# A change to a kernel

A Trainium2 kernel in raw Bass. Each change is traced through the code before it is run; then its result is given, and at the end why.

## The inputs

From the reference program:

~~~python
kernel_name = 'mk_xattn_seq_d1_seqx_r2_7c8501'
~~~

The reference program's inputs, by name, type and shape:

~~~text
x: float32 [8, 512, 1024]
ctx_2048: float32 [8, 512, 1024]
mask_Bx1x2048_bf1: bool [8, 1, 1024]
L0_xattn_Wq: float32 [512, 512]
L0_xattn_bq: float32 [512]
L0_xattn_Wk: float32 [512, 512]
L0_xattn_bk: float32 [512]
L0_xattn_Wv: float32 [512, 512]
L0_xattn_bv: float32 [512]
~~~

## The kernel

This version passes the check below. Parts that the changes do not touch are left out, as marked.

~~~python
from contextlib import ExitStack
import concourse.bass as bass
from concourse import mybir
F32 = mybir.dt.float32
F32R = mybir.dt.float32r
U8 = mybir.dt.uint8
ALU = mybir.AluOpType
ACT = mybir.ActivationFunctionType
AX_X = mybir.AxisListType.X
AX_XY = mybir.AxisListType.XY
P = 128
EPS = 1e-5
MASKED = 2.0 ** 127
def wait(eng, sem, value):
    if isinstance(value, int) and value <= 0:
        return
    eng.wait_ge(sem, value)
def settled_wait(eng, sem, value):
    wait(eng, sem, value)
    if not isinstance(value, int):
        eng.nop(nofuse=True)
class Maxima:
    HD = 32
    GH = P // HD
    QH = 512
    MASK_ROW, MAX_ROW, ROWS = 3 * HD, 3 * HD + 1, 3 * HD + 3
    JOBS = 16
    SUM_PAIR = 0
    HI, LO, MAX, HALVES = 0, 8, 16, 32
    def __init__(self, nc, ctx, T, scratch):
        GH = self.GH
        self.KT = T // P
        self.scratch = scratch
        self.nc = nc
        def sb(name, shape, dt):
            return ctx.enter_context(nc.sbuf_tensor(name, shape, dt))
        def psum(name, shape):
            return ctx.enter_context(nc.psum_tensor(name, shape, F32))
        def sem(name):
            return ctx.enter_context(nc.semaphore(name))
        self.q_sb = sb("q_sb", [P, GH, T], F32R)
        self.k_sb = sb("k_sb", [P, GH, T], F32R)
# ... lines 43 to 48 stand in the diff
        self.qk_in = [sem(f"qk_in{i}") for i in range(GH)]
        self.maxrow_in = [sem(f"maxrow_in{i}") for i in range(GH)]
        self.max_ready = sem("max_ready")
        self.max_taken = sem("max_taken")
        self.maxima_clear = sem("maxima_clear")
        self.parts_done = sem("parts_done")
# ... lines 55 to 60 stand in the diff
        pool.memset(self.q_sb[self.MASK_ROW:self.ROWS, :, :].bitcast(F32), 1.0).then_inc(self.ones_done, 1)
        pool.wait_ge(self.ones_done, 2)
        pool.memset(self.ones[:, :], 1.0).then_inc(self.ones_done, 1)
        pool.memset(self.maxima[:, :], 0.0).then_inc(self.maxima_clear, 1)
    def load_qk(self, sp, g, j):
        GH, HD = self.GH, self.HD
        q_hi, q_lo, k_hi, k_lo, v_t, mask_f, mask_b = self.scratch
        gg, s = g + j // GH, j % GH
        rows = bass.ds(gg * P + s * HD, HD)
        wait(sp, self.score_ready, self.JOBS * (4 * g + j - GH + 1))
        for part, (q_src, k_src) in enumerate(((q_hi, k_hi), (q_hi, k_lo), (q_lo, k_hi))):
            at = slice(part * HD, (part + 1) * HD)
            sp.dma_start(self.q_sb[at, s, :].bitcast(F32), q_src[rows, :]).then_inc(self.qk_in[s], 16)
            sp.dma_start(self.k_sb[at, s, :].bitcast(F32), k_src[rows, :]).then_inc(self.qk_in[s], 16)
        sp.dma_start(self.k_sb[self.MASK_ROW:self.MASK_ROW + 1, s, :].bitcast(F32),
                     mask_b[bass.ds(gg, 1), :]).then_inc(self.qk_in[s], 16)
    def load_maxrow(self, sp, g, j):
        s = j % self.GH
        sp.wait_ge(self.rows_done, 4 * g + j + 1)
        for b in range(P // self.HD):
            to = self.q_sb[self.MAX_ROW:self.ROWS, s, :].bitcast(F32).rearrange("a (n b c) -> a n b c", b=P // self.HD,
                                                                               c=self.HD)
            sp.dma_start(to[:, :, b, :], self.turned[b * self.HD:b * self.HD + 2 * self.KT, :]
                         ).then_inc(self.maxrow_in[s], 16)
    def max_job(self, pe, g, j, n):
# ... lines 86 to 88 left out
        wait(pe, self.max_taken, self.JOBS * head + n - 3)
        t, half = n // 2, n % 2
        cols = slice(half * self.QH, (half + 1) * self.QH)
        pe.matmul(self.qk_max[:, (t + 1) % 2, half, :], self.q_sb[0:self.MAX_ROW, s, t * P:(t + 1) * P],
                  self.k_sb[0:self.MAX_ROW, s, cols], start=True, stop=True).then_inc(self.max_ready, 1)
    def take_max(self, dve, g, j, n):
        head = 4 * g + j
        dve.wait_ge(self.max_ready, self.JOBS * head + n + 1)
        if n == 0:
            wait(dve, self.rows_done, head)
# ... lines 99 to 101 left out
    def take_rows(self, dve, g, j):
        head, KT = 4 * g + j, self.KT
        dve.wait_ge(self.max_taken, self.JOBS * (head + 1))
        halves = self.maxima[:, self.HALVES:self.HALVES + 2 * KT].rearrange("p (n o) -> p n o", o=2)
        dve.tensor_reduce(self.maxima[:, self.MAX:self.MAX + KT], halves, AX_X, ALU.max).then_inc(self.parts_done, 1)
        dve.tensor_reduce(self.maxima[:, self.HI:self.HI + KT].bitcast(F32R),
# ... lines 108 to 110 left out
        with self.nc.allow_low_precision(reason="the low part of a float32r pair"):
            dve.tensor_reduce(self.maxima[:, self.LO:self.LO + KT].bitcast(F32R),
                              self.maxima[:, 0:self.HD].rearrange("p (t n) -> p n t", n=KT)[:, :, 0:3:2],
                              AX_X, ALU.add, negate=True).then_inc(self.parts_done, 1)
        dve.wait_ge(self.parts_done, 3 * head + 3)
        if not (isinstance(head, int) and head == 0):
            last = j - 1
            dve.wait_ge(self.maxrow_in[last % self.GH], 64 * (g + last // self.GH + 1))
        dve.transpose(self.turned[:, :], self.maxima[:, 0:self.HD]).then_inc(self.rows_done, 1)
# ... lines 120 to 123 left out
def before_in_bank(i):
    at = i - 1
    while bank_of(at % TILES_PER_GROUP) != bank_of(i):
        at -= 1
    return at
def project(nc, x, kv, mask, wqT, bq, wkT, bk, wvT, bv, scratch, norm_ab, mx):
    B, C, T = x.shape
    CT = C // P
    TT = T // P
    HALF = 512
    NH = T // HALF
    HD = 32
    HEADS = C // HD
# ... lines 137 to 143 stand in the diff
        def sb(name, shape, dt):
            return ctx.enter_context(nc.sbuf_tensor(name, shape, dt))
        def sem(name):
            return ctx.enter_context(nc.semaphore(name))
        w_hi = sb("w_hi", [P, 3, CT, C], F32R)
        w_lo = sb("w_lo", [P, 3, CT, C], F32R)
        raw = sb("raw", [P, 4, T], F32)
        in_hi = sb("in_hi", [P, 2 * CT, T], F32R)
# ... lines 152 to 158 stand in the diff
        bqk = sb("bqk", [P, 2, CT], F32)
        bv_sb = sb("bv_sb", [P, C], F32)
        sum4 = sb("sum4", [P, CT], F32)
        sq4 = sb("sq4", [P, CT], F32)
        sums = sb("sums", [P, B * CT], F32)
        sqs = sb("sqs", [P, B * CT], F32)
        nval = sb("nval", [P, B], F32)
        rn = sb("rn", [P, B], F32)
        mean = sb("mean", [P, B * CT], F32)
# ... lines 168 to 178 stand in the diff
        raw_in = [sem(f"raw_in{i}") for i in range(4)]
        mask_in = sem("mask_in")
        hi_done = sem("hi_done")
        lo_done = sem("lo_done")
        mask_done = sem("mask_done")
        maskrow_done = sem("maskrow_done")
        nval_done = sem("nval_done")
        xm_done = sem("xm_done")
        sq_done = sem("sq_done")
        stat_done = sem("stat_done")
        mm_done = sem("mm_done")
# ... lines 190 to 196 stand in the diff
        block = ctx.enter_context(nc.Block())
        def over_batches(eng, body):
            body(0, first=True)
            with eng.Fori(1, B - 1) as b:
                body(b)
            body(B - 1, last=True)
        @block.sync
# ... lines 204 to 209 stand in the diff
            def load_kv(b, r):
                settled_wait(sp, lo_done, 8 * b + 1 + r)
                sp.wait_ge(xm_done, 4 * b + 1 + r)
                sp.dma_start(raw[:, r, :], channels(kv, b, r)).then_inc(raw_in[r], 16)
            def channels(src, b, r):
                if isinstance(b, int):
                    return src[b, r * P:(r + 1) * P, :]
                return src[bass.ds(b, 1), r * P:(r + 1) * P, :].rearrange("a p t -> (a p) t")
            def load_mask(b):
                settled_wait(sp, mask_done, b)
                row = mask[b] if isinstance(b, int) else mask[bass.ds(b, 1)].rearrange("a o t -> (a o) t")
                sp.dma_start(mask_u8[:, :], row.broadcast_to([P, T])).then_inc(mask_in, 16)
            def store_masks(b):
                sp.wait_ge(maskrow_done, b + 1)
                for g in range(CT):
                    sp.dma_start(mask_f[bass.ds(b * CT + g, 1), :], mask_sb[0:1, :]).then_inc(mask_stored, 16)
                    sp.dma_start(mask_b[bass.ds(b * CT + g, 1), :],
                                 mask_row.bitcast(F32)).then_inc(mask_stored, 16)
            def store(b, n, o):
                sp.wait_ge(evac_done, TPB * b + TILES * n + 2 * o + 2)
                rows = bass.ds(b * C + o * P, P)
                hi, lo = ((q_hi, q_lo), (k_hi, k_lo))[n]
                sp.dma_start(hi[rows, :], out_hi[:, o % 2, :].bitcast(F32)).then_inc(stored[o % 2], 16)
                sp.dma_start(lo[rows, :], out_lo[:, o % 2, :].bitcast(F32)).then_inc(stored[o % 2], 16)
            def store_v(b, part):
                sp.wait_ge(evac_done, TPB * b + 2 * TILES + (part + 1) * TT // 2)
                tiles = slice(part * TT // 2, (part + 1) * TT // 2)
                for g in range(CT):
# ... lines 238 to 247 stand in the diff
            load_w(1, wkT)
            load_w(2, wvT)
            def body(b, first=False, last=False):
                if last:
                    for s in stored:
                        sp.wait_ge(s, 4 * 32)
                    sp.wait_ge(mask_stored, B * CT * 32)
                    mx.load_qk(sp, 0, 0)
                for o in range(CT):
                    if first and o < 2:
                        load_kv(b, 2 * o)
                        load_kv(b, 2 * o + 1)
                    if first and o == 2:
                        store_masks(0)
                    if not last and o == 2:
                        load_mask(b + 1)
                    if not last and o == 3:
                        for r in range(CT):
                            load_x(b + 1, r)
                    store(b, 0, o)
                    if last and o < 2:
                        mx.load_qk(sp, 0, o + 1)
                for o in range(CT):
                    if not last and o == 3:
                        store_masks(b + 1)
                    store(b, 1, o)
                if last:
                    mx.load_maxrow(sp, 0, 0)
                else:
                    for r in range(CT):
                        load_kv(b + 1, r)
                for part in range(2):
                    store_v(b, part)
# ... lines 281 to 299 stand in the diff
                if r == 0:
                    wait(act, stat_done, 2 * b)
                act.activation(xm[:, :], xm[:, :], ACT.Square, accum_out=sq4[:, r:r + 1]).then_inc(sq_done, 1)
            def evacuate_hi(b, n, i):
                o, half = i // NH, i % NH
                t = TILES * n + i
                act.wait_ge(mm_done, TPB * b + t + 1)
                if half == 0:
# ... lines 308 to 317 stand in the diff
                    if first and 1 <= i <= CT:
                        square(0, i - 1)
                    if first and i == CT - 1:
                        weight_hi(1)
                    if first and i in (CT, CT + 1):
                        part_hi(0, 4, 2 * (i - CT))
                        part_hi(0, 4, 2 * (i - CT) + 1)
                    if not first and i < CT:
# ... lines 326 to 335 stand in the diff
                else:
                    for r in range(CT):
                        square(b + 1, r)
# ... lines 339 to 353 stand in the diff
                dve.tensor_reduce(nval[:, bass.ds(b, 1)], mask_sb[:, :], AX_X, ALU.add).then_inc(nval_done, 1)
            def part_lo(b, first, r):
                dve.wait_ge(hi_done, 8 * b + first + r + 1)
                wait(dve, mm_done, TPB * b - TPB + TILES if first == 0 else TPB * b)
                dve.tensor_tensor(in_lo[:, first + r, :], raw[:, r, :], in_hi[:, first + r, :].bitcast(F32),
                                  ALU.subtract).then_inc(lo_done, 1)
            def times_mask(b, r):
                settled_wait(dve, sq_done, 4 * b + r)
                if r == 0:
                    wait(dve, stat_done, 2 * b)
                wait(dve, mask_done, b + 1)
                dve.tensor_tensor_reduce(xm[:, :], raw[:, r, :], mask_sb[:, :], 1.0, 0.0, ALU.mult,
                                         ALU.add, sum4[:, r:r + 1]).then_inc(xm_done, 1)
            def keep_sums(b):
                dve.wait_ge(xm_done, 4 * b + 4)
                dve.tensor_copy(sums[:, bass.ds(b * CT, CT)], sum4[:, :]).then_inc(stat_done, 1)
                settled_wait(dve, sq_done, 4 * b + 4)
                dve.tensor_copy(sqs[:, bass.ds(b * CT, CT)], sq4[:, :]).then_inc(stat_done, 1)
            def evacuate_lo(b, n, i):
                o, half = i // NH, i % NH
                t = TILES * n + i
                dve.wait_ge(outhi_done, 2 * TILES * b + t + 1)
                if half == 0:
                    wait(dve, stored[o % 2], 32 * (4 * b + 2 * n + o // 2))
                cols = slice(half * HALF, (half + 1) * HALF)
                dve.scalar_tensor_tensor(out_lo[:, o % 2, cols], ps[t % BANKS][:, :], bqk[:, n, o:o + 1],
                                         out_hi[:, o % 2, cols].bitcast(F32), ALU.add,
                                         ALU.subtract).then_inc(evac_done, 1)
            def evacuate_v(b, i):
                t = 2 * TILES + i
                settled_wait(dve, mm_done, TPB * b + t + 1)
                wait(dve, v_stored, 32 * CT * b)
                dve.tensor_tensor(v_sb[:, :, i, :], ps[t % BANKS][:, :].rearrange("p (h d) -> p h d", d=HD),
                                  bv_sb[:, :].rearrange("p (h d) -> p h d", d=HD),
                                  ALU.add).then_inc(evac_done, 1)
            def norm():
                dve.wait_ge(stat_done, 2 * B)
                dve.wait_ge(nval_done, B)
                dve.reciprocal(rn[:, :], nval[:, :]).then_inc(chain, 1)
                dve.wait_ge(chain, 1)
                by_batch = rn[:, :].rearrange("p (b o) -> p b o", o=1).broadcast_to([P, B, CT])
# ... lines 395 to 401 left out
                dve.tensor_tensor(sqs[:, :], var[:, :], mean2[:, :], ALU.subtract).then_inc(root, 1)
# ... lines 403 to 408 left out
                                         ALU.mult).then_inc(chain, 1)
                dve.wait_ge(chain, 7)
            def first_heads(t):
                if t == MAX0:
                    dve.wait_ge(mx.maxima_clear, 1)
                if MAX0 <= t < MAX0 + mx.KT:
                    for n in (2 * (t - MAX0), 2 * (t - MAX0) + 1):
                        mx.take_max(dve, 0, 0, n)
                if t == ROWS0:
                    mx.take_rows(dve, 0, 0)
                if t == ROWS1:
                    mx.take_rows(dve, 0, 1)
                if MAX1 <= t < MAX1 + mx.KT:
# ... lines 422 to 431 stand in the diff
                    evacuate_lo(b, 0, i)
                    if first and i < CT:
                        times_mask(0, i)
                    if first and i == CT - 1:
                        weight_lo(1)
                    if first and i in (CT, CT + 1):
                        part_lo(0, 4, 2 * (i - CT))
                        part_lo(0, 4, 2 * (i - CT) + 1)
                    if not first and i < CT:
                        part_lo(b, 4, i)
                    if last:
                        first_heads(i)
                if first:
# ... lines 445 to 451 stand in the diff
                    if not last and i == CT:
                        take_mask(b + 1)
                    if last:
                        first_heads(TILES + i)
                for i in range(TT):
                    evacuate_v(b, i)
                    if not last and i < CT:
                        times_mask(b + 1, i)
                    if not last and i == CT:
                        keep_sums(b + 1)
                    if last:
                        first_heads(2 * TILES + i)
                    if last and i == CT:
# ... lines 465 to 467 left out
        def _(pe):
            def products(b, t, pairs):
                wait(pe, evac_done, TPB * b + t - BANKS + 1)
                for n, (lhsT, rhs) in enumerate(pairs):
                    mm = pe.matmul(ps[t % BANKS][:, :], lhsT, rhs, start=(n == 0), stop=(n == len(pairs) - 1))
                mm.then_inc(mm_done, 1)
            def parts(a_hi, a_lo, b_hi, b_lo):
                return [(a_hi, b_hi), (a_hi, b_lo), (a_lo, b_hi)]
            def first_heads(t):
                if t == MAX0:
                    pe.wait_ge(mx.ones_done, 3)
                if MAX0 <= t < MAX0 + mx.KT:
                    for n in (2 * (t - MAX0), 2 * (t - MAX0) + 1):
                        mx.max_job(pe, 0, 0, n)
                if MAX1 <= t < MAX1 + mx.KT:
                    for n in (2 * (t - MAX1), 2 * (t - MAX1) + 1):
# ... lines 484 to 493 stand in the diff
                        for c in range(CT):
                            pairs += parts(w_hi[:, n, c, out], w_lo[:, n, c, out],
                                           in_hi[:, 4 * n + c, cols], in_lo[:, 4 * n + c, cols])
                        products(b, TILES * n + i, pairs)
# ... lines 498 to 504 stand in the diff
                    for c in range(CT):
                        pairs += parts(in_hi[:, 4 + c, rows], in_lo[:, 4 + c, rows],
                                       w_hi[:, 2, c, :], w_lo[:, 2, c, :])
                    products(b, 2 * TILES + i, pairs)
                    if last:
                        first_heads(2 * TILES + i)
            over_batches(pe, body)
def attend(nc, x, out, scratch, sum_rows, recip_rows, norm_ab, mx):
    B, C, T = x.shape
    HD, GH, QH, JOBS, ROWS = mx.HD, mx.GH, mx.QH, mx.JOBS, mx.ROWS
    NG = B * C // P
    KT = T // P
    TILES = ((0, 1, 2, 3), (4, 5, 6, 7))
    PHASES = len(TILES)
    SCALE = float(HD) ** -0.5
    assert GH == 4 and KT == 8 and T == 2 * QH and JOBS == 2 * KT
# ... lines 521 to 523 left out
    with ExitStack() as ctx:
        def sb(name, shape, dt):
            return ctx.enter_context(nc.sbuf_tensor(name, shape, dt))
        def psum(name, shape):
            return ctx.enter_context(nc.psum_tensor(name, shape, F32))
        def sem(name):
            return ctx.enter_context(nc.semaphore(name))
        v_sb = sb("v_sb_", [P, GH, KT * HD], F32)
        vv_sb = sb("vv_sb", [P, GH, KT, 2 * HD], F32)
        probs = sb("probs", [P, 2, KT, T], F32)
# ... lines 534 to 549 left out
        table = sb("table", [P, 1], F32)
        recip_c = sb("recip_c", [P, T // HD], F32)
        score = psum("score", [P, 3, QH])
        q_sb, k_sb, qk_max, pv, ones = mx.q_sb, mx.k_sb, mx.qk_max, mx.pv, mx.ones
        max_taken, score_ready, pv_taken, maxrow_in = mx.max_taken, mx.score_ready, mx.pv_taken, mx.maxrow_in
# ... lines 555 to 577 left out
        table_back = sem("table_back")
# ... lines 579 to 605 left out
        HEADS = GH * NG
# ... lines 607 to 614 left out
        def exists(f):
            return not isinstance(f, int) or f >= 0
# ... lines 617 to 625 left out
        def halves():
            return [slice(h * QH, (h + 1) * QH) for h in range(2)]
        @block.sync
        def _(sp):
            def load_v(g, j):
                gg, s = g + j // GH, j % GH
                wait(sp, vsq_ready, 2 * (4 * g + j - GH + 1))
                sp.dma_start(v_sb[:, s, :], v_t[bass.ds(gg * P, P), s * KT * HD:(s + 1) * KT * HD]
                             ).then_inc(v_in[s], 16)
            def regroup(f):
                wait(sp, scaled, 2 * f)
                for j in range(GH):
                    settled_wait(sp, pv_taken, 4 * f + j + 1)
                    for n, cols in enumerate(halves()):
                        for dst, at in ((mean_raw, 2 * n), (sq_raw, 2 * n + 1)):
                            sp.dma_start(dst[j * HD:(j + 1) * HD, cols], pv_sb[at * HD:(at + 1) * HD, j, :]
                                         ).then_inc(regrouped[j], 16)
            def sums_to_queries(f):
                sp.wait_ge(sums_taken, 2 * f + 2)
                sp.dma_start(sum_rows[bass.ds(f * GH, GH), :], sum_sb[0:P:HD, :]).then_inc(sums_stored, 16)
                sp.wait_ge(sums_stored, 16 * (f + 1))
                wait(sp, recipm_done, f)
# ... lines 648 to 651 left out
            def recip_to_channels(f):
# ... lines 653 to 655 left out
                settled_wait(sp, recip_stored, 16 * (f + 1))
                wait(sp, scaled, 2 * f)
                for h in range(GH):
                    sp.dma_start(recip[h * HD:(h + 1) * HD, :],
                                 recip_rows[bass.ds(f * GH + h, 1), :].broadcast_to([HD, T])
                                 ).then_inc(recip_in, 16)
            def load_x(f):
                wait(sp, out_stored, 16 * f)
                sp.dma_start(x_sb, x_rows[bass.ds(f * P, P), :]).then_inc(x_in, 16)
            def load_last():
                sp.wait_ge(score_ready, TILES_PER_GROUP * LAST + 2 * KT)
                sp.dma_start(mask_last, mask_f[LAST:LAST + 1, :].broadcast_to([P, T])).then_inc(mask_last_in, 16)
                sp.wait_ge(first_added, 2 * (4 * LAST + ALONE + 1))
                sp.wait_ge(pv_done, PHASES * (4 * LAST + ALONE + 1))
                sp.dma_start(x_last, x_rows[LAST * P:(LAST + 1) * P, :]).then_inc(x_last_in, 16)
            def store_last(half):
                cols = halves()[half]
                sp.wait_ge(last_out, half + 1)
                sp.dma_start(out_rows[LAST * P:(LAST + 1) * P, cols], x_last[:, cols]).then_inc(last_stored, 16)
# ... lines 675 to 680 stand in the diff
                for j in range(GH):
                    if has_head(g, j + 1):
                        mx.load_maxrow(sp, g, j + 1)
                    if has_head(g, j + 3):
                        mx.load_qk(sp, g, j + 3)
                        load_v(g, j + 3)
                    if j == 0 and exists(g - 1):
                        regroup(g - 1)
                    if j == 1 and exists(g - 1):
                        sums_to_queries(g - 1)
                    if j == 2 and exists(g - 1):
                        recip_to_channels(g - 1)
                    if j == 3 and exists(g - 2):
                        store_out(g - 2)
                    if j == 3 and exists(g - 1):
                        load_x(g - 1)
# ... lines 697 to 706 left out
        def _(pe):
            def scores(g, j, kt, half):
                if kt == 0 and half == 0:
                    pe.wait_ge(maxrow_in[j], 64 * (g + 1))
                i = 2 * KT * j + 2 * kt + half
                n = i % TILES_PER_PHASE
                if is_last(g) and j >= ALONE:
                    if n == 3:
                        pe.wait_ge(max_taken, JOBS * HEADS)
                    pe.wait_ge(probs_ready, TILES_PER_GROUP * g + (i - 5 if n == 7 else i - n))
                else:
                    wait(pe, probs_ready, TILES_PER_GROUP * g + before_in_bank(i) + 1)
                pe.matmul(score_at(g, j, i), k_sb[0:ROWS, j, kt * P:(kt + 1) * P],
                          q_sb[0:ROWS, j, halves()[half]], start=True, stop=True).then_inc(score_ready, 1)
            def products(g, j, p):
                head = 4 * g + j
                pe.wait_ge(probs_ready, 2 * KT * head + 2 * TILES[p][-1] + 2)
                if p == 0:
                    pe.wait_ge(vsq_ready, 2 * (head + 1))
                    wait(pe, pv_taken, head)
                for kt in TILES[p]:
                    for half, cols in enumerate(halves()):
                        mm = pe.matmul(pv[64 * half:64 * half + 64, :], vv_sb[:, j, kt, :],
                                       probs[:, j % 2, kt, cols], start=(kt == 0), stop=(kt == KT - 1))
                mm.then_inc(pv_done, 1)
            def sums(f, jobs):
                late = (GH - LATE) if is_last(f) else 0
                pe.wait_ge(totalled, 4 * f + 4 - late)
                wait(pe, late_total, late)
                pe.wait_ge(max_taken, jobs)
                for half, cols in enumerate(halves()):
                    for h in range(GH):
                        mm = pe.matmul(qk_max[h * HD:(h + 1) * HD, mx.SUM_PAIR, half, :], ones[:, :],
                                       added[:, h, cols], start=True, stop=True)
                    mm.then_inc(sums_ready, 1)
            def body(g):
                for j in range(GH):
                    head = 4 * g + j
                    for p in range(PHASES):
                        for n in range(2 * TILES[p][0], 2 * TILES[p][-1] + 2):
                            if n == 2 and j == 1 and exists(g - 1):
                                pe.wait_ge(sums_taken, 2 * g)
                            if has_head(g, j + 2):
                                mx.max_job(pe, g, j + 2, n)
# ... lines 751 to 755 left out
                        elif exists(g - 1):
                            products(g - 1, GH - 1, PHASES - 1)
                        if j == 0 and p == PHASES - 1 and exists(g - 1):
# ... lines 759 to 761 left out
            sums(LAST, JOBS * HEADS)
        @block.scalar
        def _(act):
            def square_v(g, j):
                s = j % GH
                act.wait_ge(v_in[s], 16 * (g + j // GH + 1))
                wait(act, pv_done, PHASES * (4 * g + j - GH + 1))
                v = v_sb[:, s, :].rearrange("p (k d) -> p k d", d=HD)
                act.activation(vv_sb[:, s, :, 0:HD], v, ACT.Copy).then_inc(vsq_ready, 1)
                act.activation(vv_sb[:, s, :, HD:2 * HD], v, ACT.Square).then_inc(vsq_ready, 1)
            def exp(g, j, kt):
                head = 4 * g + j
                if kt == 0:
                    wait(act, pv_done, PHASES * (head - 1))
                    late = head - 1 - (4 * LAST + LATE) if is_last(g) else 0
                    wait(act, totalled, head - 1 - max(late, 0))
                    wait(act, late_total, late)
                for half, cols in enumerate(halves()):
                    i = 2 * KT * j + 2 * kt + half
                    act.wait_ge(score_ready, TILES_PER_GROUP * g + i + 1)
                    act.activation(probs[:, j % 2, kt, cols], score_at(g, j, i), ACT.Exp, scale=SCALE
                                   ).then_inc(probs_ready, 1)
            def take_pv(g, j):
                act.wait_ge(pv_done, PHASES * (4 * g + j + 1))
                wait(act, regrouped[j], 64 * g)
                act.activation(pv_sb[:, j, :], pv[:, :], ACT.Copy).then_inc(pv_taken, 1)
            def take_sums(f):
                wait(act, sums_stored, 16 * f)
                for half, cols in enumerate(halves()):
                    act.wait_ge(sums_ready, 2 * f + half + 1)
                    act.activation(sum_sb[:, cols], qk_max[:, mx.SUM_PAIR, half, :], ACT.Copy
                                   ).then_inc(sums_taken, 1)
            def mean_squared(f):
                act.wait_ge(scaled, 2 * f + 2)
                wait(act, prod_done, 2 * f)
# ... lines 797 to 805 left out
            def root(f):
                act.wait_ge(relu_done, f + 1)
                act.activation(std, sq[:, :], ACT.Sqrt).then_inc(std_done, 1)
                if not (isinstance(f, int) and f == LAST - 1):
                    act.activation(table[:, :], ones[:, 0:1], ACT.Exp).then_inc(table_back, 1)
            def normalise_last():
                act.wait_ge(x_last_in, 16)
                act.activation(x_last, x_last, ACT.Identity, bias=norm_ab[:, 1, LAST:LAST + 1],
                               scale=norm_ab[:, 0, LAST:LAST + 1]).then_inc(x_last_done, 1)
            def mean_squared_last(half):
                cols = halves()[half]
                act.wait_ge(last_mean, half + 1)
                act.wait_ge(prod_done, 2 * LAST)
                act.activation(std[:, cols], mean[:, cols], ACT.Square).then_inc(last_meansq, 1)
            def root_last(half):
                cols = halves()[half]
                act.wait_ge(last_var, half + 1)
# ... lines 823 to 834 stand in the diff
                            mean_squared(g - 1)
                        if p == 0 and has_head(g, j + 1):
                            square_v(g, j + 1)
                        if p == 0 and j:
                            take_pv(g, j - 1)
                        if p == 0 and not j and exists(g - 1):
                            take_pv(g - 1, GH - 1)
                        if p == 1 and j == 0 and exists(g - 2):
                            normalise(g - 2)
                            relu(g - 2)
                        if p == 1 and j == 0 and exists(g - 1):
                            take_sums(g - 1)
                        if p == 1 and j == 1 and exists(g - 2):
# ... lines 848 to 861 left out
        def _(dve):
            def add_first(g, j, half):
                head = 4 * g + j
                cols = halves()[half]
                dve.wait_ge(probs_ready, 2 * KT * head + 6)
                late = head - 1 - (4 * LAST + LATE) if is_last(g) else 0
                if half == 0:
                    wait(dve, totalled, head - 1 - max(late, 0))
                dve.tensor_reduce(first3[:, j % 2, cols], probs[:, j % 2, 0:3, cols].rearrange("p k q -> p q k"),
                                  AX_X, ALU.add).then_inc(first_added, 1)
            def add_late(j):
                head = 4 * LAST + j
                dve.wait_ge(sums_ready, 2 * LAST)
                dve.wait_ge(probs_ready, 2 * KT * head + 10)
                dve.tensor_tensor(added[:, j, :], probs[:, j % 2, 3, :], probs[:, j % 2, 4, :], ALU.add
                                  ).then_inc(late_added, 1)
                for n, kt in enumerate((5, 6, 7)):
                    dve.wait_ge(probs_ready, 2 * KT * head + 2 * kt + 2)
# ... lines 880 to 886 left out
            def invert(f):
                settled_wait(dve, sums_in, 32 * (f + 1))
                wait(dve, recipm_done, f)
                dve.reciprocal(recip_mask[:, 0, :, :], sum_c[:, :, :]).then_inc(recip_done, 1)
                settled_wait(dve, recip_done, f + 1)
                wait(dve, recip_stored, 16 * f)
                dve.tensor_reduce(recip_m[:, :, :], recip_mask[:, :, :, :].rearrange("p n h e -> p h e n"),
                                  AX_X, ALU.mult).then_inc(recipm_done, 1)
            def take_ab(f):
                wait(dve, xn_done, f)
# ... lines 897 to 905 left out
            def variance(f):
                dve.wait_ge(meansq_done, f + 1)
                dve.tensor_tensor(sq[:, :], sq[:, :], std, ALU.subtract).then_inc(var_done, 1)
            def by_query(t, half):
                return t[:, halves()[half]].rearrange("p (c f) -> p c f", f=HD)[:, :, 0]
# ... lines 911 to 915 left out
            def turn_sums(half):
                cols = halves()[half]
                dve.wait_ge(sums_taken, 2 * LAST + half + 1)
                dve.wait_ge(totalled, 4 * LAST + ALONE + 1)
                dve.transpose(sums_turn[:, cols], sum_sb[:, cols]).then_inc(sums_turned, 1)
            def invert_last(half):
                per = QH // HD
# ... lines 923 to 925 left out
            def mask_recip(half):
                per = QH // HD
                at = slice(half * per, (half + 1) * per)
                def blocks(t):
                    return t[:, halves()[half]].rearrange("p (c f) -> p c f", f=HD)
                dve.wait_ge(last_recip, half + 1)
                dve.wait_ge(mask_turned, 1)
                spread = recip_c[:, at].rearrange("p (c o) -> p c o", o=1).broadcast_to([P, per, HD])
                dve.tensor_tensor(blocks(recip_spread), blocks(mask_turn), spread, ALU.mult).then_inc(last_masked, 1)
            def turn_recip(half):
                cols = halves()[half]
                dve.wait_ge(last_masked, half + 1)
                dve.transpose(recip[:, cols], recip_spread[:, cols]).then_inc(recip_turned, 1)
            def mean_last(half):
                cols = halves()[half]
                dve.wait_ge(recip_turned, half + 1)
                dve.tensor_tensor(mean[:, cols], mean_raw[:, cols], recip[:, cols], ALU.mult).then_inc(last_mean, 1)
            def square_last(half):
                cols = halves()[half]
                dve.tensor_tensor(sq[:, cols], sq_raw[:, cols], recip[:, cols], ALU.mult).then_inc(last_sq, 1)
            def variance_last(half):
                cols = halves()[half]
                dve.wait_ge(last_sq, half + 1)
                dve.wait_ge(last_meansq, half + 1)
                dve.tensor_tensor(sq[:, cols], sq[:, cols], std[:, cols], ALU.subtract).then_inc(last_var, 1)
            def times_std_last(half):
                cols = halves()[half]
                dve.wait_ge(last_std, half + 1)
                dve.wait_ge(x_last_done, 1)
                dve.tensor_tensor(x_last[:, cols], x_last[:, cols], std[:, cols], ALU.mult).then_inc(last_prod, 1)
            def plus_mean_last(half):
                cols = halves()[half]
                dve.wait_ge(last_prod, half + 1)
                dve.tensor_tensor(x_last[:, cols], x_last[:, cols], mean[:, cols], ALU.add).then_inc(last_out, 1)
            def body(g):
                for j in range(GH):
                    for p in range(PHASES):
                        if has_head(g, j + 2):
                            for n in range(2 * TILES[p][0], 2 * TILES[p][-1] + 2):
                                mx.take_max(dve, g, j + 2, n)
                            if p == PHASES - 1:
                                mx.take_rows(dve, g, j + 2)
# ... lines 968 to 972 left out
                        if j == 2 and p == 0 and exists(g - 1):
# ... lines 974 to 1000 left out
        def _(pool):
            def add_last(g, j, n):
                head, kt = 4 * g + j, n + 4
                pool.wait_ge(probs_ready, 2 * KT * head + 2 * kt + 2)
                if n == 0:
                    wait(pool, totalled, head)
# ... lines 1007 to 1012 left out
            def total(g, j):
# ... lines 1014 to 1016 left out
                if j == 0:
                    wait(pool, sums_ready, 2 * g)
                pool.tensor_tensor(added[:, j, :], last5[:, :], first3[:, j % 2, :], ALU.add).then_inc(totalled, 1)
            def divide(f):
# ... lines 1021 to 1023 left out
                wait(pool, out_done, 2 * f)
                pool.tensor_tensor(mean, mean_raw[:, :], recip[:, :], ALU.mult).then_inc(scaled, 1)
                pool.tensor_tensor(sq[:, :], sq_raw[:, :], recip[:, :], ALU.mult).then_inc(scaled, 1)
            def variance(f):
                pool.wait_ge(meansq_done, f + 1)
                pool.tensor_tensor(sq[:, :], sq[:, :], std, ALU.subtract).then_inc(var_done, 1)
# ... lines 1030 to 1036 left out
            def body(g):
                for j in range(GH):
                    late = is_last(g) and j >= LATE
                    if j == 0 and exists(g - 1):
# ... lines 1041 to 1047 left out
                    if j == 0 and exists(g - 2):
                        variance(g - 2)
                    if j == 2 and exists(g - 2):
                        times_std(g - 2)
                        plus_mean(g - 2)
                    if j == 3 and exists(g - 1) and not is_last(g):
# ... lines 1054 to 1060 left out
def cross_attention(nc, x, kv, mask, wqT, bq, wkT, bk, wvT, bv, out):
    B, C, T = x.shape
    groups = B * C // P
    def dram(name, shape):
        return nc.dram_tensor(name, shape, F32, kind="Internal").ap()
    scratch = [dram(n, (B * C, T)) for n in ("q_hi", "q_lo", "k_hi", "k_lo", "v_rows")]
# ... lines 1067 to 1069 left out
    with ExitStack() as ctx:
        norm_ab = ctx.enter_context(nc.sbuf_tensor("norm_ab", [P, 2, groups], F32))
        mx = Maxima(nc, ctx, T, scratch)
        project(nc, x, kv, mask, wqT, bq, wkT, bk, wvT, bv, scratch, norm_ab, mx)
        attend(nc, x, out, scratch, sum_rows, recip_rows, norm_ab, mx)
# ... lines 1075 to 1096 left out
~~~

## The check

Each version is built for the chip and then run in the instruction-level simulator with its race detector on. The run must end, and the outputs must be finite and agree with the reference within bounds. A version can fail by a data race, a semaphore race, a deadlock, NaN or inf, wrong values, a read of memory that it has not written, or a refusal by the build. The simulator fills memory that was never written with NaN and refuses most reads of bytes that still belong to an earlier tile.

## Change 1, to the kernel above

~~~diff
--- before.py
+++ after.py
@@ -43,6 +43,7 @@
         self.maxima = sb("maxima", [P, self.HALVES + 2 * self.KT], F32)
         self.turned = sb("turned", [P, self.HD], F32)
         self.ones = sb("ones", [P, self.HD], F32)
+        self.v_rows = sb("v_sb", [P, self.KT * P * GH], F32)
         self.qk_max = psum("qk_max", [P, 2, 2, self.QH])
         self.pv = psum("pv", [P, self.QH])
         self.ones_done = sem("ones_done")
@@ -55,6 +56,7 @@
         self.rows_done = sem("rows_done")
         self.score_ready = sem("score_ready")
         self.pv_taken = sem("pv_taken")
+        self.v_stored = sem("v_stored")
     def constants(self, pool):
         pool.memset(self.k_sb[self.MASK_ROW:self.ROWS, :, :].bitcast(F32), 1.0).then_inc(self.ones_done, 1)
         pool.wait_ge(self.ones_done, 1)
@@ -137,7 +139,7 @@
     BANKS = 3
     TILES = CT * NH
     TPB = 2 * TILES + TT
-    MAX0, ROWS0, MAX1, ROWS1 = 2, 11, 12, 21
+    MAX0, ROWS0, MAX1, ROWS1 = 3, 11, 12, 21
     assert TPB % BANKS == 0 and CT == 4 and NH == 2
     q_hi, q_lo, k_hi, k_lo, v_t, mask_f, mask_b = scratch
     with ExitStack() as ctx:
@@ -152,7 +154,7 @@
         in_lo = sb("in_lo", [P, 2 * CT, T], F32R)
         out_hi = sb("out_hi", [P, 2, T], F32R)
         out_lo = sb("out_lo", [P, 2, T], F32R)
-        v_sb = sb("v_sb", [P, HEADS, TT, HD], F32)
+        v_sb = mx.v_rows[:, :].rearrange("p (h t d) -> p h t d", t=TT, d=HD)
         xm = sb("xm", [P, T], F32)
         mask_u8 = sb("mask_u8", [P, T], U8)
         mask_sb = sb("mask_sb", [P, T], F32)
@@ -168,11 +170,15 @@
         mean2 = sb("mean2", [P, B * CT], F32)
         var = sb("var", [P, B * CT], F32)
         mask_row = mx.k_sb[mx.MASK_ROW:mx.MASK_ROW + 1, mx.GH - 1, :]
-        v_flat = v_sb[:, :, :, :].rearrange("p h t d -> p (h t d)")
+        v_flat = mx.v_rows
         w_raw = [out_hi[:, :, :].bitcast(F32).rearrange("p s (c o) -> p (s c) o", o=C)]
         w_raw += [v_flat[:, i * CT * C:(i + 1) * CT * C].rearrange("p (c o) -> p c o", o=C) for i in range(2)]
         ps = [ctx.enter_context(nc.psum_tensor(f"proj{i}", [P, HALF], F32)) for i in range(BANKS)]
         w_in = [sem(f"w_in{i}") for i in range(3)]
+        wq_hi_done = sem("wq_hi_done")
+        wq_lo_done = sem("wq_lo_done")
+        first_hi = sem("first_hi")
+        first_lo = sem("first_lo")
         w_hi_done = sem("w_hi_done")
         w_lo_done = sem("w_lo_done")
         consts_in = sem("consts_in")
@@ -190,7 +196,7 @@
         outhi_done = sem("outhi_done")
         evac_done = sem("evac_done")
         stored = [sem(f"stored{i}") for i in range(2)]
-        v_stored = sem("v_stored")
+        v_stored = mx.v_stored
         mask_stored = sem("mask_stored")
         chain = sem("chain")
         root = sem("root")
@@ -204,6 +210,13 @@
         def _(sp):
             def load_w(j, w):
                 sp.dma_start(w_raw[j], w.rearrange("(c p) o -> p c o", p=P)).then_inc(w_in[j], 16)
+            def load_wq(o):
+                cols = slice(o * P, (o + 1) * P)
+                sp.dma_start(w_raw[0][:, :, cols], wqT[:, cols].rearrange("(c p) o -> p c o", p=P)
+                             ).then_inc(w_in[0], 16)
+            def load_first_x(r, half):
+                cols = slice(half * HALF, (half + 1) * HALF)
+                sp.dma_start(raw[:, r, cols], x[0, r * P:(r + 1) * P, cols]).then_inc(raw_in[r], 16)
             def load_x(b, r):
                 wait(sp, lo_done, 8 * b - 3 + r)
                 sp.dma_start(raw[:, r, :], channels(x, b, r)).then_inc(raw_in[r], 16)
@@ -238,10 +251,13 @@
                     sp.dma_start(v_t[bass.ds(b * C + g * P, P), :].rearrange(
                                      "p (h t d) -> p h t d", h=4, d=HD)[:, :, tiles, :],
                                  v_sb[:, 4 * g:4 * g + 4, tiles, :]).then_inc(v_stored, 16)
+            load_wq(0)
+            for half in range(NH):
+                for r in range(CT):
+                    load_first_x(r, half)
+            for o in range(1, CT):
+                load_wq(o)
             load_mask(0)
-            load_w(0, wqT)
-            for r in range(CT):
-                load_x(0, r)
             sp.dma_start(bqk[:, 0, :], bq).then_inc(consts_in, 16)
             sp.dma_start(bqk[:, 1, :], bk).then_inc(consts_in, 16)
             sp.dma_start(bv_sb[:, :], bv.rearrange("(a o) -> a o", a=1).broadcast_to([P, C])).then_inc(consts_in, 16)
@@ -281,19 +297,31 @@
             over_batches(sp, body)
             for s in stored:
                 sp.wait_ge(s, B * 4 * 32)
-            sp.wait_ge(v_stored, B * CT * 32)
             sp.wait_ge(mask_stored, B * CT * 32)
         @block.gpsimd
         def _(pool):
             mx.constants(pool)
         @block.scalar
         def _(act):
+            def query_weight_hi(o):
+                cols = slice(o * P, (o + 1) * P)
+                act.wait_ge(w_in[0], 16 * (o + 1))
+                act.activation(w_hi[:, 0, :, cols], w_raw[0][:, :, cols], ACT.Copy).then_inc(wq_hi_done, 1)
+            def first_part_hi(r, half):
+                cols = slice(half * HALF, (half + 1) * HALF)
+                act.wait_ge(raw_in[r], 16 * (half + 1))
+                act.activation(in_hi[:, r, cols], raw[:, r, cols], ACT.Copy).then_inc((first_hi, hi_done)[half], 1)
+            def cast_mask(b):
+                settled_wait(act, mask_in, 16 * b + 16)
+                settled_wait(act, mask_stored, 32 * CT * b)
+                wait(act, xm_done, 4 * b)
+                act.activation(mask_sb[:, :], mask_u8[:, :], ACT.Copy).then_inc(mask_done, 1)
             def weight_hi(j):
                 act.wait_ge(w_in[j], 16)
                 act.activation(w_hi[:, j, :, :], w_raw[j], ACT.Copy).then_inc(w_hi_done, 1)
             def part_hi(b, first, r):
                 wait(act, mm_done, TPB * b - TPB + TILES if first == 0 else TPB * b)
-                act.wait_ge(raw_in[r], 32 * b + (16 if first == 0 else 32))
+                act.wait_ge(raw_in[r], 32 * b + (32 if first == 0 else 48))
                 act.activation(in_hi[:, first + r, :], raw[:, r, :], ACT.Copy).then_inc(hi_done, 1)
             def square(b, r):
                 act.wait_ge(xm_done, 4 * b + r + 1)
@@ -308,10 +336,15 @@
                     wait(act, stored[o % 2], 32 * (4 * b + 2 * n + o // 2))
                 act.activation(out_hi[:, o % 2, half * HALF:(half + 1) * HALF], ps[t % BANKS][:, :],
                                ACT.Identity, bias=bqk[:, n, o:o + 1]).then_inc(outhi_done, 1)
-            weight_hi(0)
-            for r in range(CT):
-                part_hi(0, 0, r)
+            query_weight_hi(0)
+            for half in range(NH):
+                for r in range(CT):
+                    first_part_hi(r, half)
+            for o in range(1, CT):
+                query_weight_hi(o)
+            cast_mask(0)
             act.wait_ge(consts_in, 48)
+            act.wait_ge(wq_lo_done, CT)
             def body(b, first=False, last=False):
                 for i in range(TILES):
                     evacuate_hi(b, 0, i)
@@ -326,10 +359,12 @@
                         part_hi(b, 4, i)
                 for i in range(TILES):
                     evacuate_hi(b, 1, i)
-                    if first and i == CT:
+                    if first and i == 0:
                         weight_hi(2)
                     if not last and i < CT:
                         part_hi(b + 1, 0, i)
+                    if not last and i == CT:
+                        cast_mask(b + 1)
                 if last:
                     act.wait_ge(chain, 5)
                     act.activation(mean2[:, :], var[:, :], ACT.Sqrt).then_inc(root, 1)
@@ -339,15 +374,22 @@
             over_batches(act, body)
         @block.vector
         def _(dve):
+            def query_weight_lo(o):
+                cols = slice(o * P, (o + 1) * P)
+                dve.wait_ge(wq_hi_done, o + 1)
+                dve.tensor_tensor(w_lo[:, 0, :, cols], w_raw[0][:, :, cols], w_hi[:, 0, :, cols].bitcast(F32),
+                                  ALU.subtract).then_inc(wq_lo_done, 1)
+            def first_part_lo(r, half):
+                cols = slice(half * HALF, (half + 1) * HALF)
+                dve.wait_ge((first_hi, hi_done)[half], r + 1)
+                dve.tensor_tensor(in_lo[:, r, cols], raw[:, r, cols], in_hi[:, r, cols].bitcast(F32),
+                                  ALU.subtract).then_inc((first_lo, lo_done)[half], 1)
             def weight_lo(j):
-                dve.wait_ge(w_hi_done, j + 1)
+                dve.wait_ge(w_hi_done, j)
                 dve.tensor_tensor(w_lo[:, j, :, :], w_raw[j], w_hi[:, j, :, :].bitcast(F32),
                                   ALU.subtract).then_inc(w_lo_done, 1)
             def take_mask(b):
-                settled_wait(dve, mask_in, 16 * b + 16)
                 settled_wait(dve, mask_stored, 32 * CT * b)
-                wait(dve, xm_done, 4 * b)
-                dve.tensor_copy(mask_sb[:, :], mask_u8[:, :]).then_inc(mask_done, 1)
                 dve.wait_ge(mask_done, b + 1)
                 dve.tensor_scalar(mask_row, mask_sb[mx.MASK_ROW:mx.MASK_ROW + 1, :], MASKED, -MASKED, ALU.mult,
                                   ALU.add).then_inc(maskrow_done, 1)
@@ -422,10 +464,13 @@
                     for n in (2 * (t - MAX1), 2 * (t - MAX1) + 1):
                         mx.take_max(dve, 0, 1, n)
             dve.wait_ge(mx.ones_done, 1)
+            query_weight_lo(0)
+            for half in range(NH):
+                for r in range(CT):
+                    first_part_lo(r, half)
+            for o in range(1, CT):
+                query_weight_lo(o)
             take_mask(0)
-            weight_lo(0)
-            for r in range(CT):
-                part_lo(0, 0, r)
             dve.wait_ge(consts_in, 48)
             def body(b, first=False, last=False):
                 for i in range(TILES):
@@ -445,7 +490,7 @@
                     keep_sums(0)
                 for i in range(TILES):
                     evacuate_lo(b, 1, i)
-                    if first and i == CT + 2:
+                    if first and i == 1:
                         weight_lo(2)
                     if not last and i < CT:
                         part_lo(b + 1, 0, i)
@@ -484,10 +529,15 @@
                         mx.max_job(pe, 0, 1, n)
             def body(b, first=False, last=False):
                 for n in range(2):
-                    if first:
-                        pe.wait_ge(w_lo_done, n + 1)
-                    pe.wait_ge(lo_done, 8 * b + 4 + 4 * n)
+                    if first and n:
+                        pe.wait_ge(w_lo_done, 1)
+                    if not first or n:
+                        pe.wait_ge(lo_done, 8 * b + 4 + 4 * n)
                     for i in range(TILES):
+                        if first and n == 0 and i < NH:
+                            pe.wait_ge((first_lo, lo_done)[i], CT)
+                        if first and n == 0 and i % NH == 0:
+                            pe.wait_ge(wq_lo_done, i // NH + 1)
                         out = slice((i // NH) * P, (i // NH + 1) * P)
                         cols = slice((i % NH) * HALF, (i % NH + 1) * HALF)
                         pairs = []
@@ -498,7 +548,7 @@
                         if last:
                             first_heads(TILES * n + i)
                 if first:
-                    pe.wait_ge(w_lo_done, 3)
+                    pe.wait_ge(w_lo_done, 2)
                 for i in range(TT):
                     rows = slice(i * P, (i + 1) * P)
                     pairs = []
@@ -675,6 +725,7 @@
             def store_out(f):
                 sp.wait_ge(out_done, 2 * f + 2)
                 sp.dma_start(out_rows[bass.ds(f * P, P), :], x_sb).then_inc(out_stored, 16)
+            sp.wait_ge(mx.v_stored, B * (C // P) * 32)
             for j in range(3):
                 load_v(0, j)
             def body(g):
@@ -823,12 +874,14 @@
                 act.activation(sq[:, cols], sq[:, cols], ACT.Relu).then_inc(last_relu, 1)
                 act.wait_ge(last_relu, half + 1)
                 act.activation(std[:, cols], sq[:, cols], ACT.Sqrt).then_inc(last_std, 1)
-            square_v(0, 0)
+            act.activation(table[:, :], ones[:, 0:1], ACT.Exp).then_inc(table_back, 1)
             def body(g):
                 for j in range(GH):
                     for p in range(PHASES):
                         for kt in TILES[p]:
                             exp(g, j, kt)
+                        if p == 0 and j == 0 and not exists(g - 1):
+                            square_v(g, 0)
                         if p == 0 and j == 0 and exists(g - 2):
                             mean_squared(g - 2)
                         if p == 0 and j == 3 and is_last(g):
~~~

### Trace

1. The hunks in order.
- `Maxima.__init__`: adds `v_rows`, SBUF `[128, 8*128*4]` F32, 16 KiB per partition; adds `v_stored`.
- `project`: `MAX0` goes from 2 to 3. `v_sb` becomes a view of `mx.v_rows`, and `v_flat` the tensor itself.
- New semaphores `wq_hi_done`, `wq_lo_done`, `first_hi`, `first_lo`.
- Sync: `load_wq(o)` (four DMAs on `w_in[0]`), `load_first_x(r, half)` (two DMAs on each `raw_in[r]`). The final `v_stored` wait moves to `attend`.
- Scalar: `query_weight_hi`, `first_part_hi`, `cast_mask`; `part_hi` thresholds become 32 and 48; `weight_hi(2)` moves to i == 0.
- Vector: `query_weight_lo`, `first_part_lo`; `weight_lo` waits `w_hi_done` at j; the mask cast leaves `take_mask`; `weight_lo(2)` moves to i == 1.
- Tensor: waits for the first batch are split by half and by weight column block; the `w_lo_done` counts drop by one.
- `attend`: sync waits `v_stored`; scalar starts with an Exp into `table`, and `square_v(0, 0)` moves after the first four `exp` calls.

2. `v_rows`: 4096 elements equals 16 heads * 8 tiles * 32. `w_raw[1]` and `w_raw[2]` take 2048 elements each, so they fill it exactly. The name `v_sb` does not clash with `v_sb_` in `attend`. The tensor now lives through `attend`, which costs 16 KiB there. Much of that allocation list (lines 534 to 549) is left out, so the total cannot be formed.

3. Could `v_sb` be overwritten while `store_v` drains past the end of `project`? The tensor belongs to the outer stack, so no `attend` tensor takes its bytes. `sp.wait_ge(mx.v_stored, B * (C // P) * 32)` asks for 128 per batch. `store_v` gives 2 parts * 4 groups * 16 = 128. The wait precedes `load_v(0, j)`, the first read of `v_t`. Closed.

4. `MAX0 = 3`: the jobs of head 0 run at t = 3..10, two per t, 16 in all. `ROWS0` is 11, and head 1 runs at 12..19 with `ROWS1` 21. The same constants drive PE and DVE, so `take_rows` still comes after the sixteenth `take_max`. Closed.

5. Weights of the query. `load_wq(0..3)` each write a 128-column block of `w_raw[0]`, which is a view of `out_hi`. All four increment `w_in[0]` by 16. Sync issues `load_wq(0)`, eight x DMAs, then `load_wq(1)`, `(2)`, `(3)`, with no wait between any of them. The readers are `act.wait_ge(w_in[0], 16 * (o + 1))` for o = 0..3. At o = 0 the threshold is 16 while up to four DMAs may be adding to the semaphore. Does 16 prove that block 0 landed?

6. The Trainium skill's DMA page on semaphore increments states that each of up to 16 engines posts its own +1. It says that two DMAs in flight on one semaphore can fill each other's counts, so an intermediate multiple of 16 does not prove that the earlier transfer landed. Its part on HWDGE ordering adds that completion is not FIFO per issuing engine. Only 64 on `w_in[0]` proves anything about a given block. The waits at 16, 32 and 48 can be met by increments of later blocks.

7. The same question for x. `load_first_x(r, 0)` and `load_first_x(r, 1)` both add 16 to `raw_in[r]`. They are separated by three other DMAs on sync and by no wait. For r = 0, `act.wait_ge(raw_in[r], 16 * (half + 1))` is 16 at half 0. If engines of the half-1 DMA post before the last engines of the half-0 DMA, 16 is reached with part of `raw[:, 0, 0:512]` not written. The activation then reads bytes that a DMA may still be writing. At half 1 the threshold is 32, the full total, so that read is safe. Nothing else guards the half-0 read: the preceding ACT instruction is `query_weight_hi(0)`, whose own wait has the same defect.

8. Do other semaphores show partial waits of this sort? `qk_in[s]` is kept per slot, `maxrow_in` is waited at 64 for four DMAs, `consts_in` at 48 for three, and `v_stored` and `mask_stored` at whole-batch totals. `stored[o % 2]` is waited at multiples of 32 for two DMAs, and the next pair is issued only after `evac_done`, hence after that wait. None of these settles the new waits; they are a different pattern.

9. Later counts. `raw_in[r]` is 32 after x of batch 0, 48 after kv, 64 after x of batch 1, 80 after kv. `part_hi` asks 32b+32 (x, b >= 1) and 32b+48 (kv). Correct. `load_kv(0, r)` waits `lo_done` at 1+r, given by `first_part_lo(r, 1)`, and `xm_done`. Closed.

10. PE in batch 0: i = 0 waits `first_lo` 4 and `wq_lo_done` 1; i = 1 waits `lo_done` 4; i = 2, 4, 6 wait `wq_lo_done` 2, 3, 4. For n = 1, `w_lo_done` 1 and `lo_done` 8; v waits 2. DVE `weight_lo(1)` waits `w_hi_done` 1 and `weight_lo(2)` waits 2. `evacuate_hi` overwrites `out_hi` only after `act.wait_ge(wq_lo_done, CT)`. No cycle.

11. `cast_mask` now writes `mask_sb` on ACT. Readers of the old mask are the stores (`mask_stored` 128b), `times_mask` (`xm_done` 4b), the `mask_row` write (through the stores), and the `nval` reduce. That reduce precedes `times_mask` of the same batch in the strict FIFO of VectorE, so `xm_done` 4b covers it. For b+1 = 1, ACT waits at n = 1, i = 4, after sync has issued `store_masks(0)` and `load_mask(1)` at o = 2. No deadlock.

12. `square_v(0, 0)` after `exp` kt 0..3: PE `products` waits `vsq_ready` 2, while the first exps need only scores, and `exists(g - 1)` is false only for g = 0. The new Exp reads `ones`, which the pool wrote in the previous block, and it increments `table_back`. Any wait on that semaphore is in left-out lines.

13. Ranking. The faults of steps 5 to 7 come first, at ACT's first instructions: `w_in[0]` at 16 can be met by any of four unordered DMAs, and `raw_in[r]` at 16 by either of two. Values may well be right on a favourable schedule, but the counts identify no transfer. The expected failure is a semaphore race at the start of `project`. The remaining doubt is whether the detector treats increments from one issuing queue as ordered, and the unseen space total.

Verdict before the run: it fails with a semaphore race (chance of passing: 27 in 100).

### Result

The version failed with a semaphore race.

~~~text
SemaphoreRace: Activation (I-438) waits for semaphore $127 raw_in0 >= 16, which can be met by SP (I-53) (incremented it to 16) and also by SP (I-57) (incremented it to 32): on hardware the wait may pass after either.
~~~

## Trying a fix

Step 7 found it: I-53 and I-57 are the two halves' loads on `raw_in0`, and the half-0 wait for 16 cannot tell them apart. Step 6 finds the same slip on `w_in[0]`. Each of these loads, awaited separately while another on its semaphore can be in flight, gets its own semaphore; `part_hi` must then follow the `raw_in` counts.

~~~diff
--- before.py
+++ after.py
@@ -184,4 +184,6 @@
         consts_in = sem("consts_in")
         raw_in = [sem(f"raw_in{i}") for i in range(4)]
+        first_in = [sem(f"first_in{i}") for i in range(4)]
+        wq_in = w_in[:1] + [sem(f"wq_in{i}") for i in range(1, CT)]
         mask_in = sem("mask_in")
         hi_done = sem("hi_done")
@@ -214,8 +216,9 @@
                 cols = slice(o * P, (o + 1) * P)
                 sp.dma_start(w_raw[0][:, :, cols], wqT[:, cols].rearrange("(c p) o -> p c o", p=P)
-                             ).then_inc(w_in[0], 16)
+                             ).then_inc(wq_in[o], 16)
             def load_first_x(r, half):
                 cols = slice(half * HALF, (half + 1) * HALF)
-                sp.dma_start(raw[:, r, cols], x[0, r * P:(r + 1) * P, cols]).then_inc(raw_in[r], 16)
+                sp.dma_start(raw[:, r, cols], x[0, r * P:(r + 1) * P, cols]
+                             ).then_inc((first_in, raw_in)[half][r], 16)
             def load_x(b, r):
                 wait(sp, lo_done, 8 * b - 3 + r)
@@ -306,9 +309,9 @@
             def query_weight_hi(o):
                 cols = slice(o * P, (o + 1) * P)
-                act.wait_ge(w_in[0], 16 * (o + 1))
+                act.wait_ge(wq_in[o], 16)
                 act.activation(w_hi[:, 0, :, cols], w_raw[0][:, :, cols], ACT.Copy).then_inc(wq_hi_done, 1)
             def first_part_hi(r, half):
                 cols = slice(half * HALF, (half + 1) * HALF)
-                act.wait_ge(raw_in[r], 16 * (half + 1))
+                act.wait_ge((first_in, raw_in)[half][r], 16)
                 act.activation(in_hi[:, r, cols], raw[:, r, cols], ACT.Copy).then_inc((first_hi, hi_done)[half], 1)
             def cast_mask(b):
@@ -322,5 +325,5 @@
             def part_hi(b, first, r):
                 wait(act, mm_done, TPB * b - TPB + TILES if first == 0 else TPB * b)
-                act.wait_ge(raw_in[r], 32 * b + (32 if first == 0 else 48))
+                act.wait_ge(raw_in[r], 32 * b + (16 if first == 0 else 32))
                 act.activation(in_hi[:, first + r, :], raw[:, r, :], ACT.Copy).then_inc(hi_done, 1)
             def square(b, r):
~~~

Every early wait now counts one DMA only. `raw_in[r]` stands at 16 after the second half of x, 32 after kv and 48 after the next x, which matches `part_hi`. Seven semaphores are added, and their total cannot be formed. The larger doubt is a hidden second fault: the extra `table_back` increment may disturb waits in left-out lines of `attend`, and the space total there is also unseen. Chance of passing: 77 in 100.

The patched version passed the check.

The pass confirms that the patch cures the reported race in the simulator; it was not run on a chip. The split loads and their early starts stay, and no order is added. No run tested the `wq_in` lines alone. "Every early wait now counts one DMA only" is too wide: `act.wait_ge(consts_in, 48)` counts three, safely, as 48 is their total. The forecast's `table_back` doubt was a guess at left-out lines.

## Why change 1 failed

The rule is from the Trainium skill's DMA page: each engine of a DMA posts its own increment, so while two DMAs on one semaphore are in flight, only their full total shows that either has landed. Before the change, `load_x` put one DMA on `raw_in[r]`, with the next held back by `lo_done`, and `load_w(0, wqT)` put one on `w_in[0]`. That page reports stale data seen on trn2 from this pattern, so a chip could read stale `raw` bytes. This kernel on a chip: not run.

The trace in hindsight. The forecast before the first run was right. Steps 6 and 7 decided it, and they hold.

The message names one of the two suspects that step 13 ranked together. The other, the shared use of `w_in[0]`, is absent from the patched version, and no run showed it failing or passing alone. The failing run settles step 13's doubt about the detector: increments from one issuing queue are not taken as ordered here. The space doubt of step 2 rested on left-out lines; it closes because the change was built and ran in the simulator. Step 12's `table_back` count also rested on left-out lines. The patched version leaves that line unchanged and passes, which clears it in the simulator.

To carry over. When a change splits one DMA into several, check whether any wait falls on a partial total of a semaphore that they share while more than one of them can be in flight. Issue order on the same queue does not say which transfer met the count.
